# A change to a kernel

A Trainium2 kernel in raw Bass. Each change is traced through the code before it is run; then its result is given, and at the end why.

## The inputs

From the reference program:

~~~python
kernel_name = 'mk_sandwich_d1_jaxref_r8_332a55'
_drawn_inputs = setup_inputs
def setup_inputs(seed: int=0):
    np.random.seed(seed)
    _w = jnp.asarray
    def _L0_attn_setup():
        import jax, jax.numpy as jnp
        import numpy as np
        B, L, H, N2 = (8, 256, 128, 32)
        def s4_kernel(log_dt, C_re, C_im, log_A_re, A_im, L):
            dt = jnp.exp(log_dt)
            C = C_re + 1j * C_im
            A = -jnp.exp(log_A_re) + 1j * A_im
            dtA = A * dt[:, None]
            Ck = C * (jnp.exp(dtA) - 1.0) / A
            K = jnp.exp(dtA[:, :, None] * jnp.arange(L, dtype=jnp.float32))
            return 2.0 * jnp.einsum('hn,hnl->hl', Ck, K).real
        key = jax.random.key(seed)
        ks = jax.random.split(key, 8)
        return {'x': jax.random.normal(ks[0], (B, L, H), dtype=jnp.float32), 'log_dt': jax.random.uniform(ks[1], (H,), dtype=jnp.float32) * (np.log(0.1) - np.log(0.001)) + np.log(0.001), 'C_re': jax.random.normal(ks[2], (H, N2), dtype=jnp.float32), 'C_im': jax.random.normal(ks[3], (H, N2), dtype=jnp.float32), 'log_A_re': jax.random.normal(ks[4], (H, N2), dtype=jnp.float32), 'A_im': jnp.ones((H, N2), dtype=jnp.float32), 'D': jax.random.normal(ks[5], (H,), dtype=jnp.float32), 'W': jax.random.normal(ks[6], (2 * H, H), dtype=jnp.float32) * (1.0 / np.sqrt(H)), 'b': jax.random.normal(ks[7], (2 * H,), dtype=jnp.float32) * 0.01}
    _L0_attn_in = _L0_attn_setup()
    def _L0_ffn_setup():
        import jax, jax.numpy as jnp
        import numpy as np
        DIM = 128
        HIDDEN = 384
        SCALE = 1.0 / 127.0
        def _dequant(w_int, dtype):
            return w_int.astype(dtype) * jnp.asarray(SCALE, dtype)
        key = jax.random.key(seed)
        k_x, k_g, k_u, k_d = jax.random.split(key, 4)
        x = jax.random.normal(k_x, (4, 256, DIM), dtype=jnp.float32)
        w_gate = jax.random.randint(k_g, (HIDDEN, DIM), -127, 128, dtype=jnp.int32)
        w_up = jax.random.randint(k_u, (HIDDEN, DIM), -127, 128, dtype=jnp.int32)
        w_down = jax.random.randint(k_d, (DIM, HIDDEN), -127, 128, dtype=jnp.int32)
        return {'x': x, 'w_gate': w_gate, 'w_up': w_up, 'w_down': w_down}
    _L0_ffn_in = _L0_ffn_setup()
    _d = {'L0_attn_x': _L0_attn_in['x'], 'L0_attn_log_dt': _L0_attn_in['log_dt'], 'L0_attn_C_re': _L0_attn_in['C_re'], 'L0_attn_C_im': _L0_attn_in['C_im'], 'L0_attn_log_A_re': _L0_attn_in['log_A_re'], 'L0_attn_A_im': _L0_attn_in['A_im'], 'L0_attn_D': _L0_attn_in['D'], 'L0_attn_W': _L0_attn_in['W'], 'L0_attn_b': _L0_attn_in['b'], 'L0_ffn_w_gate': _L0_ffn_in['w_gate'], 'L0_ffn_w_up': _L0_ffn_in['w_up'], 'L0_ffn_w_down': _L0_ffn_in['w_down']}
    _x0 = _d['L0_attn_x']
    _d['L0_attn_x'] = jax.random.normal(jax.random.fold_in(jax.random.key(seed), 1), (8, 512, 128), dtype=_x0.dtype)
    del _x0
    return _d
def setup_inputs(seed=0):
    import zlib
    import numpy as np
    out = dict(_drawn_inputs(seed))
    spreads = {'L0_attn_A_im': (1.0, 0.2)}
    factors = {'L0_attn_b': 8.0}
    for name, (base, spread) in spreads.items():
        noise = np.random.default_rng([zlib.crc32(name.encode()), seed]).standard_normal(out[name].shape)
        drawn = base * np.exp(spread * noise) if base else spread * noise
        out[name] = jnp.asarray(drawn.astype(out[name].dtype))
    for name, factor in factors.items():
        out[name] = (out[name] * factor).astype(out[name].dtype)
    return out
~~~

## The kernel

This version passes the check below. Parts that the changes do not touch are left out, as marked.

~~~python
from contextlib import ExitStack
import numpy as np
import concourse.bass as bass
from concourse import mybir
B, L, H, N2 = 8, 512, 128, 32
HID = 384
P = 128
M = L // 2
MT = M // P
F = L
FT = F // P
T = L // P
J = HID // P
HQ = H // 2
NR = 32
NA = L // NR
NA1 = NA + 1
PAIR = 2
EPS = 1e-5
SCALE = 1.0 / 127.0
ROUND = 1.5 * 2.0**23
TWO_PI = 6.283185
UNIT = T * H
# ... lines 24 to 29 left out
def shape_constants():
    m, f = np.arange(M), np.arange(F)
    angle = np.pi * np.outer(2 * m + 1, 2 * f + 1) / (4.0 * L)
    trig = np.stack([np.cos(angle), np.sin(angle)])
    fwd = trig.reshape(2, MT, P, F).transpose(2, 0, 1, 3).reshape(P, -1)
# ... lines 35 to 45 stand in the diff
    es = ExitStack()
    with es:
        def sb(name, shape, dt=F32):
            return es.enter_context(nc.sbuf_tensor(name, shape, dt))
        def sem(name):
            return es.enter_context(nc.semaphore(name))
        x_tok = sb("x_tok", [P, B, T, H])
        u_tok = sb("u_tok", [P, B, T, H])
        fold = sb("fold", [P, 2, MT, B, H])
        spec = sb("spec", [P, 2, FT, B, H])
# ... lines 56 to 63 stand in the diff
        w_out = sb("w_out", [H, 2 * H])
        bias3 = sb("bias3", [3, 2 * H])
        parts3 = sb("parts3", [3, 3])
        bias_b = sb("bias_b", [3, 3, 2 * H], BF16)
        ones3 = sb("ones3", [3, P], BF16)
        w_int = sb("w_int", [P, 3 * HID], I32)
        w_ffn = sb("w_ffn", [P, 3 * HID])
        half_neg = sb("half_neg", [P, PAIR * T])
        eps_t = sb("eps_t", [P, PAIR * T])
        zero_t = sb("zero_t", [P, PAIR * T])
        held = sb("held", [P, 1])
        small = sb("small", [P, 19, HQ])
        st = sb("st", [P, 2, PAIR * T, 6])
        mv = sb("mv", [P, 2, PAIR * T, 2])
        rs = sb("rs", [P, 2, PAIR * T])
        nb = sb("nb", [P, 2, PAIR * T])
        st3 = sb("st3", [P, 2, T, 6])
        mv3 = sb("mv3", [P, 2, T, 2])
        rs3 = sb("rs3", [P, 2, T])
        nb3 = sb("nb3", [P, 2, T])
        vh = sb("vh", [P, 2, L], F32R)
        vl = sb("vl", [P, 2, L], F32R)
        wh = sb("wh", [P, 2 * HID], F32R)
        wl = sb("wl", [P, 2 * HID], F32R)
        GA, GB = HQ * NA1, HQ * NR
        pool_a = sb("pool_a", [P, 2 * GA + 2 * GA + GA])
        mag_a = pool_a[:, 0:GA].rearrange("p (h k) -> p h k", h=HQ)
        t_a = pool_a[:, GA:2 * GA]
        u_a = pool_a[:, GA:3 * GA].rearrange("p (v k) -> p v k", v=2)
        k_a = pool_a[:, 3 * GA:5 * GA].rearrange("p (v k) -> p v k", v=2)
        ypre = pool_a[:, 0:2 * L].rearrange("p (s l) -> p s l", s=2)
        yact = pool_a[:, 2 * L:4 * L].rearrange("p (s l) -> p s l", s=2)
        th = pool_a[:, 4 * L:6 * L].rearrange("p (s t h) -> p s t h", s=2, t=T)
        tbuf = pool_a[:, 6 * L:8 * L].rearrange("p (s t h) -> p s t h", s=2, t=T)
        odd = pool_a[:, 8 * L:9 * L].rearrange("p (s m) -> p s m", s=2)
        pool_b = sb("pool_b", [P, 3 * GB])
        mag_b, t_b, k_b = (pool_b[:, GB * k:GB * (k + 1)] for k in range(3))
        yspec = pool_b[:, 0:4 * UNIT].rearrange("p (s c f h) -> p s c f h", s=2, c=2, f=FT)
        term = pool_b[:, 4 * UNIT:8 * UNIT].rearrange("p (s c f h) -> p s c f h", s=2, c=2, f=FT)
        term_p = pool_b[:, 8 * UNIT:10 * UNIT].rearrange("p (c f h) -> p c f h", c=2, f=FT)
        bias_w = pool_b[0:3, 10 * UNIT:12 * UNIT].rearrange("p (k o) -> p k o", k=4)
        pool_c = sb("pool_c", [P, 3 * GB])
        b_mat = pool_c[:, 0:GB].rearrange("p (h r) -> p h r", h=HQ)
        p_mat = pool_c[:, GB:2 * GB].rearrange("p (h k) -> p h k", h=HQ)
        k2s = pool_c[0:2 * NA, 2 * GB:3 * GB].rearrange("p (h r) -> p h r", h=HQ)
# ... lines 109 to 115 stand in the diff
        bank = [es.enter_context(nc.psum_tensor(f"bank{i}", [P, 512], F32)) for i in range(8)]
        ssm_in, gen_in, fwd_in, inv_in, misc_in, ffn_in, setup_p, bias_step = (sem(n) for n in "ssm_in gen_in fwd_in inv_in misc_in ffn_in setup_p bias_step".split())
        bias_ready, w_half, ffn_w, ffn_wh, ffn_wl, g_exp, g_rate, g_arg_a = (sem(n) for n in "bias_ready w_half ffn_w ffn_wh ffn_wl g_exp g_rate g_arg_a".split())
# ... lines 119 to 125 stand in the diff
        x1_done, bn3, mv3_s, step3, rs3_s, v_done, vt_done, vh_done = (sem(n) for n in "x1_done bn3 mv3_s step3 rs3_s v_done vt_done vh_done".split())
        vl_done, gu_done, silu_done, h_done, dn_done, bn4, mv4, step4 = (sem(n) for n in "vl_done gu_done silu_done h_done dn_done bn4 mv4 step4".split())
        rs4, w4_done, o_done, stored = (sem(n) for n in "rs4 w4_done o_done stored".split())
        x_in = [sem(f"x_in{j}") for j in range(B // PAIR)]
        pow_a, pow_b = gen[:, 0:NA1], gen[:, NA1:NA1 + NR]
        PH = NA1 + NR
        def rows(ap, n):
            return ap.unsqueeze(1).to_broadcast([P, n, ap.shape[1]])
        def cols(ap, n):
            return ap.unsqueeze(2).to_broadcast([P, ap.shape[1], n])
        def seq(ap, b):
            return ap[:, bass.ds(b, 1), :, :].rearrange("p a t h -> p (a t) h")
        def tile_of(ap, b, t):
# ... lines 139 to 144 stand in the diff
            with eng.Fori(lo // 2, hi // 2) as k:
                step(2 * k, 0)
                step(2 * k + 1, 1)
        block = es.enter_context(nc.Block())
        @block.sync
        def _(sp):
# ... lines 151 to 169 stand in the diff
                sp.dma_start(od[:, bass.ds(i, 1)], x_tok[:, bass.ds(i, 1)]).then_inc(stored, 16)
            sp.wait_ge(stored, 16 * B)
        @block.gpsimd
        def _(pool):
            tt = nc.gpsimd.tensor_tensor
# ... lines 175 to 179 left out
            def rstd(n, mean_var, rs_, nb_, step, done):
                k = rs_.shape[1]
                tt(rs_, mean_var[:, :, 1], eps_t[:, 0:k], ALU.add).then_inc(step, 1)
                pool.wait_ge(step, 3 * n + 1)
                tt(rs_, rs_, half_neg[:, 0:k], ALU.pow).then_inc(step, 1)
                pool.wait_ge(step, 3 * n + 2)
                tt(nb_, mean_var[:, :, 0], rs_, ALU.mult).then_inc(step, 1)
                pool.wait_ge(step, 3 * n + 3)
# ... lines 188 to 196 stand in the diff
                    for c, op in ((0, ALU.add), (1, ALU.subtract)):
                        last = tt(fold[:, c, mt, bass.ds(PAIR * j, PAIR), :], u_tok[:, bass.ds(PAIR * j, PAIR), MT + mt, :],
                                  u_tok[:, bass.ds(PAIR * j, PAIR), mt, :], op)
                last.then_inc(fold_ready, 1)
            sm = [small[:, k] for k in range(19)]
            g_, w_, cr, ci = sm[0], ssm[:, 1], ssm[:, 2], ssm[:, 3]
            count = [0]
            def s_op(out, a, b, op):
                count[0] += 1
                tt(out, a, b, op).then_inc(g_sm, 1)
            def s_wait():
# ... lines 208 to 214 stand in the diff
            s_op(sm[9], ci, w_, ALU.mult)
            s_op(sm[10], cr, w_, ALU.mult)
            s_op(sm[11], ci, g_, ALU.mult)
            s_wait()
            s_op(sm[12], sm[6], sm[7], ALU.add)
# ... lines 220 to 233 stand in the diff
            s_op(sm[5], er, sin_a[:, 0, :, NA], ALU.mult)
            s_wait()
            nc.gpsimd.tensor_scalar(sm[4], sm[4], -1.0, None, ALU.add).then_inc(g_sm, 1)
            count[0] += 1
            s_wait()
            s_op(sm[6], sm[14], sm[4], ALU.mult)
            s_op(sm[7], sm[15], sm[5], ALU.mult)
            s_op(sm[8], sm[14], sm[5], ALU.mult)
            s_op(sm[9], sm[15], sm[4], ALU.mult)
# ... lines 243 to 255 stand in the diff
                    pool.wait_ge(eo_done, i - 1)
                else:
                    pool.wait_ge(fwd_out, FT)
                if past(i, 1):
                    pool.wait_ge(im_done, i)
                tt(term_p[:, 0], spectrum(0, i), kspec[:, 1], ALU.mult).then_inc(terms_p, 1)
                tt(term_p[:, 1], spectrum(1, i), kspec[:, 0], ALU.mult).then_inc(terms_p, 1)
                pool.wait_ge(terms_p, 2 * i + 2)
                tt(yspec[:, s, 1], term_p[:, 0], term_p[:, 1], ALU.add).then_inc(im_done, 1)
            def rstd2(i, s):
                pool.wait_ge(mv2_s, i + 1)
                rstd(i, mv[:, s, 0:T], rs[:, s, 0:T], nb[:, s, 0:T], step2, rs2)
            def rstd3(i, s):
                pool.wait_ge(mv3_s, i + 1)
                rstd(i, mv3[:, s], rs3[:, s], nb3[:, s], step3, rs3_s)
            def rstd4(i, s):
# ... lines 272 to 286 stand in the diff
            rstd3(0, 0)
            rstd3(1, 1)
            rstd2(B - 2, 0)
            rstd2(B - 1, 1)
# ... lines 291 to 298 left out
            rstd4(B - 1, 1)
        @block.scalar
        def _(act):
            a = nc.scalar.activation
# ... lines 303 to 313 stand in the diff
                n = rs_.shape[1]
                for t in range(n):
                    last = a(dst(t), src(t), ACT.Identity, scale=rs_[:, t:t + 1], bias=nb_[:, t:t + 1])
                last.then_inc(done, 1)
# ... lines 318 to 362 stand in the diff
                    act.wait_ge(y_done, i - 1)
                a(odd[:, s], bank[s][:, M:2 * M], ACT.Copy).then_inc(odd_out, 1)
            def gelu(i, s):
                act.wait_ge(y_done, i + 1)
                if past(i, 2):
                    act.wait_ge(z_done, i - 1)
                a(yact[:, s], ypre[:, s], ACT.Gelu).then_inc(gelu_done, 1)
            def tanh(i, s):
                act.wait_ge(z_done, i + 1)
                if past(i, 2):
                    act.wait_ge(t_done, i - 1)
                for k in range(2):
                    g = bank[2 + 2 * s + k][:].rearrange("p (t o) -> p t o", t=2)[:, :, H:2 * H]
                    last = a(th[:, s, 2 * k:2 * k + 2, :], g, ACT.Tanh, scale=0.5)
                last.then_inc(tanh_done, 1)
            def norm2(i, s):
                act.wait_ge(rs2, i + 1)
                normalise(lambda t: tbuf[:, s, t], lambda t: tbuf[:, s, t], rs[:, s, 0:T], nb[:, s, 0:T], w2_done)
            def norm3(i, s):
                act.wait_ge(rs3_s, i + 1)
                if past(i, 2):
                    act.wait_ge(vt_done, i - 1)
                normalise(lambda t: tile_of(x_tok, i, t), lambda t: vbuf[:, s, t], rs3[:, s], nb3[:, s], v_done)
            def norm4(i, s):
                act.wait_ge(rs4, i + 1)
                if past(i, 2):
                    act.wait_ge(o_done, i - 1)
                normalise(lambda t: bank[4 + s][:, H * t:H * t + H], lambda t: tbuf[:, s, t], rs[:, s, 0:T], nb[:, s, 0:T], w4_done)
            def v_high(i, s):
                act.wait_ge(vt_done, i + 1)
                if past(i, 2):
                    act.wait_ge(gu_done, J * i - J)
                a(vh[:, s], bank[6 + s][:], ACT.Copy).then_inc(vh_done, 1)
            def silu(i, s, j):
# ... lines 397 to 399 left out
                if past(n, 2):
                    act.wait_ge(h_done, n - 1)
                a(sg[:, r], bank[2 * r][:], ACT.Silu).then_inc(silu_done, 1)
            def step(i, s, older=True):
                odd_copy(i, s)
                gelu(i, s)
                tanh(i - 1, 1 - s)
                if older:
# ... lines 408 to 414 stand in the diff
            step(B - 1, 1)
            v_high(0, 0)
            norm2(B - 2, 0)
            silu(0, 0, 0)
# ... lines 419 to 439 left out
        def _(dve):
            tt, ts, stt = nc.vector.tensor_tensor, nc.vector.tensor_scalar, nc.vector.scalar_tensor_tensor
            def moments(n, src, st_, mv_, bn, done):
                k = st_.shape[1]
                for t in range(k):
                    nc.vector.bn_stats(st_[:, t, :], src(t)).then_inc(bn, 1)
                dve.wait_ge(bn, n + k)
                nc.vector.memset(held[:], 0.0)
                for t in range(k):
# ... lines 449 to 483 stand in the diff
            dve.wait_ge(g_ck, 2)
            ts(small[:, 8], small[:, 16], gen[:, PH + 1:PH + 2], None, ALU.mult).then_inc(g_uv, 1)
            ts(small[:, 9], small[:, 16], gen[:, PH + 3:PH + 4], None, ALU.mult).then_inc(g_uv, 1)
            dve.wait_ge(g_uv, 4)
            stt(small[:, 10], small[:, 17], gen[:, PH + 3:PH + 4], small[:, 8], ALU.mult, ALU.add).then_inc(g_uv, 1)
            stt(small[:, 11], small[:, 17], gen[:, PH + 2:PH + 3], small[:, 9], ALU.mult, ALU.add).then_inc(g_uv, 1)
            dve.wait_ge(g_uv, 6)
            for v, c in ((1, 10), (0, 11)):
                tt(sin_a[:, v, :, 0:NA], sin_a[:, v, :, 0:NA], cols(small[:, c, :], NA), ALU.mult).then_inc(g_uv, 1)
            dve.wait_ge(g_uv, 8)
            dve.wait_ge(g_zero, 1)
# ... lines 495 to 511 stand in the diff
            for q in range(2):
                high = kqv[:, q, NA // 2:NA, :]
# ... lines 514 to 543 stand in the diff
                tt(yspec[:, s, 0], term[:, s, 0], term[:, s, 1], ALU.subtract).then_inc(re_done, 1)
            def unfold(i, s):
                dve.wait_ge(odd_out, i + 1)
                if past(i, 2):
                    dve.wait_ge(gelu_done, i - 1)
                tt(ypre[:, s, M:L], bank[s][:, 0:M], odd[:, s], ALU.add)
                tt(ypre[:, s, 0:M], bank[s][:, 0:M], odd[:, s], ALU.subtract).then_inc(y_done, 1)
            def gated(i, s):
                dve.wait_ge(tanh_done, i + 1)
                if past(i, 2):
                    dve.wait_ge(x1_done, i - 1)
                for k in range(2):
                    a_ = bank[2 + 2 * s + k][:].rearrange("p (t o) -> p t o", t=2)[:, :, 0:H]
                    last = stt(tbuf[:, s, 2 * k:2 * k + 2, :], th[:, s, 2 * k:2 * k + 2, :], 1.0, a_, ALU.add, ALU.mult)
                last.then_inc(t_done, 1)
            def add_u(i, s):
                dve.wait_ge(t_done, i + 1)
                tt(tbuf[:, s], tbuf[:, s], seq(u_tok, i), ALU.add).then_inc(tu_done, 1)
            def moments2(i, s):
                dve.wait_ge(tu_done, i + 1)
                moments(T * i, lambda t: tbuf[:, s, t], st[:, s, 0:T], mv[:, s, 0:T], bn2, mv2_s)
            def add_x(i, s):
                dve.wait_ge(w2_done, i + 1)
                tt(seq(x_tok, i), seq(x_tok, i), tbuf[:, s], ALU.add).then_inc(x1_done, 1)
            def moments3(i, s):
                dve.wait_ge(x1_done, i + 1)
                moments(T * i, lambda t: tile_of(x_tok, i, t), st3[:, s], mv3[:, s], bn3, mv3_s)
            def v_low(i, s):
                dve.wait_ge(vh_done, i + 1)
                tt(vl[:, s], bank[6 + s][:], vh[:, s].bitcast(F32), ALU.subtract).then_inc(vl_done, 1)
            def hidden(i, s, j):
# ... lines 575 to 577 left out
                if j == 0 and past(i, 2):
                    dve.wait_ge(dn_done, i - 1)
                tt(hb[:, s, j], sg[:, r], bank[2 * r + 1][:], ALU.mult).then_inc(h_done, 1)
            def moments4(i, s):
                dve.wait_ge(dn_done, i + 1)
                moments(T * i, lambda t: bank[4 + s][:, H * t:H * t + H], st[:, s, 0:T], mv[:, s, 0:T], bn4, mv4)
            def add_out(i, s):
                dve.wait_ge(w4_done, i + 1)
                tt(seq(x_tok, i), seq(x_tok, i), tbuf[:, s], ALU.add).then_inc(o_done, 1)
# ... lines 587 to 591 left out
                add_u(i - 1, 1 - s)
                moments2(i - 1, 1 - s)
                if older:
                    add_x(i - 2, s)
# ... lines 596 to 603 stand in the diff
            moments3(1, 1)
            step(B - 1, 1, more=False)
            v_low(0, 0)
# ... lines 607 to 634 left out
        def _(pe):
            mm = nc.tensor.matmul
            pe.wait_ge(fwd_in, 16)
# ... lines 638 to 655 stand in the diff
                last = mm(bank[4 + h // 16][0:2 * NA, NR * (h % 16):NR * (h % 16) + NR], p_mat[:, h, :], b_mat[:, h, :],
                          start=True, stop=True)
                if h % 16 == 15:
                    last.then_inc(k2_done, 1)
            pe.wait_ge(misc_in, 96)
            pe.wait_ge(k2_out, 4)
# ... lines 662 to 670 stand in the diff
                    for q in range(2):
                        n = (c * MT + mt) * 2 + q
# ... lines 673 to 695 stand in the diff
                    for ft in range(FT):
                        last = mm(bank[s][:, M * c:M * c + M], yspec[:, s, c, ft, :], inv[:, c, ft, :],
                                  start=(ft == 0), stop=(ft == FT - 1))
                last.then_inc(eo_done, 1)
            def linear(i, s):
                pe.wait_ge(gelu_done, i + 1)
                if past(i, 2):
                    pe.wait_ge(t_done, i - 1)
                for t in range(T):
                    o = bank[2 + 2 * s + t // 2][:, 2 * H * (t % 2):2 * H * (t % 2) + 2 * H]
                    mm(o, ones3[:], bias_b[:, 2], start=True, stop=False)
                    last = mm(o, yact[:, s, P * t:P * t + P], w_out[:], start=False, stop=True)
                last.then_inc(z_done, 1)
            def turn_v(i, s):
                pe.wait_ge(v_done, i + 1)
                if past(i, 2):
                    pe.wait_ge(vl_done, i - 1)
                for t in range(T):
                    last = nc.tensor.transpose(bank[6 + s][:, P * t:P * t + P], vbuf[:, s, t, :], ident[:])
                last.then_inc(vt_done, 1)
            def gate_up(i, s, j):
# ... lines 717 to 720 left out
                if past(n, 2):
                    pe.wait_ge(h_done, n - 1)
                for k in range(2):
                    o = slice(HID * k + P * j, HID * k + P * j + P)
                    mm(bank[2 * r + k][:], wh[:, o], vh[:, s, :], start=True, stop=False)
                    mm(bank[2 * r + k][:], wh[:, o], vl[:, s, :], start=False, stop=False)
                    last = mm(bank[2 * r + k][:], wl[:, o], vh[:, s, :], start=False, stop=True)
                last.then_inc(gu_done, 1)
            def down(i, s):
                pe.wait_ge(h_done, J * i + J)
                if past(i, 2):
                    pe.wait_ge(w4_done, i - 1)
                for t in range(T):
                    for j in range(J):
                        last = mm(bank[4 + s][:, H * t:H * t + H], hb[:, s, j, P * t:P * t + P],
                                  w_ffn[:, 2 * HID + H * j:2 * HID + H * j + H], start=(j == 0), stop=(j == J - 1))
# ... lines 737 to 743 stand in the diff
            def step(i, s):
# ... lines 745 to 750 stand in the diff
            step(B - 2, 0)
            turn_v(0, 0)
            pe.wait_ge(y_done, B)
# ... lines 754 to 771 left out
def kernel(L0_attn_x, L0_attn_log_dt, L0_attn_C_re, L0_attn_C_im, L0_attn_log_A_re, L0_attn_A_im, L0_attn_D,
# ... lines 773 to 775 left out
    def spread(p):
        q = np.asarray(p).reshape(2, HQ, N2).transpose(0, 2, 1)
        return np.stack([q, q], axis=1).reshape(P, HQ)
    x = np.asarray(L0_attn_x)
    log_dt = np.broadcast_to(np.asarray(L0_attn_log_dt)[:, None], (H, N2))
    arrays = {
        "x": np.concatenate([x[:, M - 1::-1], x[:, M:]], axis=1),
        "ssm": np.concatenate([spread(p) for p in (L0_attn_log_A_re, L0_attn_A_im, L0_attn_C_re, L0_attn_C_im, log_dt)], axis=1),
        "d": np.asarray(L0_attn_D).reshape(2, HQ).T,
        "w": np.asarray(L0_attn_W).T,
# ... lines 786 to 797 left out
~~~

## The check

Each version is built for the chip and then run in the instruction-level simulator with its race detector on. The run must end, and the outputs must be finite and agree with the reference within bounds. A version can fail by a data race, a semaphore race, a deadlock, NaN or inf, wrong values, a read of memory that it has not written, or a refusal by the build. The simulator fills memory that was never written with NaN and refuses most reads of bytes that still belong to an earlier tile.

## Change 1, to the kernel above

~~~diff
--- before.py
+++ after.py
@@ -35,11 +35,11 @@
     inv = trig.transpose(0, 2, 1).reshape(2, FT, P, M).transpose(2, 0, 1, 3).reshape(P, -1)
     turn = np.pi * (2 * f + 1) * (L - 1) / (4.0 * L)
     c0, s0 = np.cos(turn) / L, np.sin(turn) / L
-    rot = np.stack([c0, s0]).reshape(2, FT, P).transpose(2, 0, 1).reshape(P, -1)
+    rot = np.stack([c0, s0, -s0]).reshape(3, FT, P).transpose(2, 0, 1).reshape(P, -1)
     powers = np.concatenate([NR * np.arange(NA), [1], np.arange(NR)])
     is_re = ((np.arange(P) // N2) % 2 == 0)[:, None]
     signs = [is_re * 2.0, is_re * -2.0, ~is_re * -2.0]
-    gen = np.concatenate([np.tile(powers, (P, 1)), np.where(is_re, 0.25, 0.0), *signs], axis=1)
+    gen = np.concatenate([np.tile(powers, (P, 1)), np.where(is_re, 0.25, 0.0), *signs, np.full((P, 1), np.pi / 2)], axis=1)
     out = {"fwd": fwd, "inv": inv, "rot": rot, "gen": gen, "ident": np.eye(P), "parts3": np.eye(3)}
     return {k: np.ascontiguousarray(v, dtype=np.float32) for k, v in out.items()}
 def build(nc, d):
@@ -56,8 +56,8 @@
         kspec = sb("kspec", [P, 2, FT, H])
         fwd = sb("fwd", [P, 2, MT, F])
         inv = sb("inv", [P, 2, FT, M])
-        rot = sb("rot", [P, 2, FT])
-        gen = sb("gen", [P, NA1 + NR + 4])
+        rot = sb("rot", [P, 3, FT])
+        gen = sb("gen", [P, NA1 + NR + 5])
         ident = sb("ident", [P, P])
         ssm = sb("ssm", [P, 5, HQ])
         d_col = sb("d_col", [HQ, 2])
@@ -109,7 +109,6 @@
         kq = pool_c[0:HQ, 0:2 * L]
         kfold = pool_c[0:HQ, 2 * L:4 * L].rearrange("p (c q m) -> p c q m", c=2, q=2)
         kfold_t = pool_c[:, 4 * L:5 * L].rearrange("p (c t h) -> p c t h", c=2, t=MT)
-        rot_t = pool_c[:, 6 * L:8 * L].rearrange("p (c f h) -> p c f h", c=2, f=FT)
         vbuf = pool_c[:, 0:2 * UNIT].rearrange("p (s t h) -> p s t h", s=2, t=T)
         sg = pool_c[:, 2 * UNIT:4 * UNIT].rearrange("p (s l) -> p s l", s=2)
         hb = pool_c[:, 4 * UNIT:10 * UNIT].rearrange("p (s j l) -> p s j l", s=2, j=J)
@@ -119,7 +118,7 @@
         g_arg_b, g_mag_a, g_mag_b, g_ta, g_tb, g_tb_phase, g_ua, g_ka = (sem(n) for n in "g_arg_b g_mag_a g_mag_b g_ta g_tb g_tb_phase g_ua g_ka".split())
         g_fa, g_kb, g_fb, g_sin_a, g_sin_b, g_uv, g_sm, g_recip = (sem(n) for n in "g_fa g_kb g_fb g_sin_a g_sin_b g_uv g_sm g_recip".split())
         g_ck, g_b, g_pp, g_zero, k2_done, k2_out, kq_done, kq_out = (sem(n) for n in "g_ck g_b g_pp g_zero k2_done k2_out kq_done kq_out".split())
-        kd_added, k_folded, kt_done, kt_out, kf_done, kr_turned, ks_turned, k_ready, ln1_bn = (sem(n) for n in "kd_added k_folded kt_done kt_out kf_done kr_turned ks_turned k_ready ln1_bn".split())
+        kd_added, k_folded, kt_done, kt_out, kf_done, kr_turned, k_ready, ln1_bn = (sem(n) for n in "kd_added k_folded kt_done kt_out kf_done kr_turned k_ready ln1_bn".split())
         ln1_mv, ln1_step, ln1_rs, u_ready, fold_ready, fwd_done, fwd_out, terms = (sem(n) for n in "ln1_mv ln1_step ln1_rs u_ready fold_ready fwd_done fwd_out terms".split())
         re_done, terms_p, im_done, eo_done, odd_out, y_done, gelu_done, z_done = (sem(n) for n in "re_done terms_p im_done eo_done odd_out y_done gelu_done z_done".split())
         tanh_done, t_done, tu_done, bn2, mv2_s, step2, rs2, w2_done = (sem(n) for n in "tanh_done t_done tu_done bn2 mv2_s step2 rs2 w2_done".split())
@@ -139,6 +138,8 @@
             return ap[:, bass.ds(b, 1), t, :].rearrange("p a h -> p (a h)")
         def spectrum(c, b):
             return spec[:, c, :, bass.ds(b, 1), :].rearrange("p f a h -> p (f a) h")
+        def fwd_bank(j, ft):
+            return ft if j < 2 else 4 + ft
         def past(i, n):
             return not isinstance(i, int) or i >= n
         def unit_steps(eng, lo, hi, step):
@@ -151,19 +152,22 @@
             sp.dma_start(ssm[:], d["ssm"].rearrange("p (k h) -> p k h", k=5)).then_inc(ssm_in, 16)
             sp.dma_start(gen[:], d["gen"]).then_inc(gen_in, 16)
             xd = d["x"].rearrange("b (t p) h -> p b t h", p=P)
-            for j in range(B // PAIR):
+            def load_x(j):
                 for b in range(PAIR * j, PAIR * j + PAIR):
                     sp.dma_start(x_tok[:, b], xd[:, b]).then_inc(x_in[j], 16)
-                if j == 0:
-                    sp.dma_start(fwd[:], d["fwd"].rearrange("p (c t f) -> p c t f", c=2, t=MT)).then_inc(fwd_in, 16)
+            load_x(0)
+            sp.dma_start(fwd[:], d["fwd"].rearrange("p (c t f) -> p c t f", c=2, t=MT)).then_inc(fwd_in, 16)
+            load_x(1)
+            sp.dma_start(bias3[:], d["b"]).then_inc(misc_in, 16)
+            sp.dma_start(parts3[:], d["parts3"]).then_inc(misc_in, 16)
             sp.dma_start(ident[:], d["ident"]).then_inc(misc_in, 16)
-            sp.dma_start(rot[:], d["rot"].rearrange("p (c t) -> p c t", c=2)).then_inc(misc_in, 16)
+            sp.dma_start(rot[:], d["rot"].rearrange("p (c t) -> p c t", c=3)).then_inc(misc_in, 16)
             sp.dma_start(d_col[:], d["d"]).then_inc(misc_in, 16)
             sp.dma_start(w_out[:], d["w"]).then_inc(misc_in, 16)
-            sp.dma_start(bias3[:], d["b"]).then_inc(misc_in, 16)
-            sp.dma_start(parts3[:], d["parts3"]).then_inc(misc_in, 16)
+            load_x(2)
+            sp.dma_start(w_int[:], d["ffn"]).then_inc(ffn_in, 16)
+            load_x(3)
             sp.dma_start(inv[:], d["inv"].rearrange("p (c t m) -> p c t m", c=2, t=FT)).then_inc(inv_in, 16)
-            sp.dma_start(w_int[:], d["ffn"]).then_inc(ffn_in, 16)
             od = d["out"].rearrange("b (t p) h -> p b t h", p=P)
             with sp.Fori(0, B) as i:
                 sp.wait_ge(o_done, i + 1)
@@ -188,9 +192,9 @@
                 tt(nb_, zero_t[:, 0:k], nb_, ALU.subtract).then_inc(done, 1)
             def ln1_rstd(j):
                 pool.wait_ge(ln1_mv, j + 1)
-                if past(j, 1):
-                    pool.wait_ge(u_ready, j)
-                rstd(j, mv[:, 0], rs[:, 0], nb[:, 0], ln1_step, ln1_rs)
+                if j >= 2:
+                    pool.wait_ge(u_ready, j - 1)
+                rstd(j, mv[:, j % 2], rs[:, j % 2], nb[:, j % 2], ln1_step, ln1_rs)
             def ln1_fold(j):
                 pool.wait_ge(u_ready, j + 1)
                 for mt in range(MT):
@@ -208,7 +212,7 @@
                 pool.wait_ge(g_sm, count[0])
             pool.wait_ge(gen_in, 16)
             pool.wait_ge(g_rate, 2)
-            tt(mag_a, cols(sm[2], NA1), rows(pow_a, HQ), ALU.mult).then_inc(g_arg_a, 1)
+            tt(mag_b.rearrange("p (h r) -> p h r", h=HQ), cols(sm[2], NR), rows(pow_b, HQ), ALU.mult).then_inc(g_arg_b, 1)
             s_op(sm[6], g_, g_, ALU.mult)
             s_op(sm[7], w_, w_, ALU.mult)
             s_op(sm[8], cr, g_, ALU.mult)
@@ -220,14 +224,12 @@
             s_op(sm[14], sm[9], sm[8], ALU.subtract)
             s_op(sm[15], sm[10], sm[11], ALU.add)
             s_wait()
-            ln1_rstd(0)
             pool.wait_ge(g_recip, 1)
             s_op(sm[14], sm[14], sm[13], ALU.mult)
             s_op(sm[15], sm[15], sm[13], ALU.mult)
-            ln1_fold(0)
-            ln1_rstd(1)
+            ln1_rstd(0)
             pool.wait_ge(g_mag_a, 1)
-            pool.wait_ge(g_sin_a, 1)
+            pool.wait_ge(g_sin_a, 2)
             er = mag_a[:, :, NA]
             sin_a = k_a.rearrange("p v (h k) -> p v h k", h=HQ)
             s_op(sm[4], er, sin_a[:, 1, :, NA], ALU.mult)
@@ -243,13 +245,18 @@
             s_wait()
             tt(sm[16], sm[6], sm[7], ALU.add).then_inc(g_ck, 1)
             tt(sm[17], sm[8], sm[9], ALU.subtract).then_inc(g_ck, 1)
+            ln1_fold(0)
             pool.wait_ge(g_mag_b, 1)
             pool.wait_ge(g_sin_b, 1)
             tt(b_mat, mag_b.rearrange("p (h r) -> p h r", h=HQ), k_b.rearrange("p (h r) -> p h r", h=HQ), ALU.mult).then_inc(g_b, 1)
+            ln1_rstd(1)
+            ln1_rstd(2)
+            pool.wait_ge(ffn_w, 1)
+            pool.wait_ge(ffn_wh, 1)
+            tt(wl[:], w_ffn[:, 0:2 * HID], wh[:].bitcast(F32), ALU.subtract).then_inc(ffn_wl, 1)
             ln1_fold(1)
-            with pool.Fori(2, 4) as j:
-                ln1_rstd(j)
-                ln1_fold(j)
+            ln1_fold(2)
+            ln1_rstd(3)
             def product(i, s):
                 pool.wait_ge(k_ready, 2)
                 if past(i, 2):
@@ -272,15 +279,16 @@
                 pool.wait_ge(mv4, i + 1)
                 rstd(i, mv[:, s, 0:T], rs[:, s, 0:T], nb[:, s, 0:T], step4, rs4)
             product(0, 0)
-            pool.wait_ge(ffn_w, 1)
-            pool.wait_ge(ffn_wh, 1)
-            tt(wl[:], w_ffn[:, 0:2 * HID], wh[:].bitcast(F32), ALU.subtract).then_inc(ffn_wl, 1)
             product(1, 1)
+            ln1_fold(3)
+            pool.wait_ge(fwd_out, 2 * FT)
             product(2, 0)
             def step(i, s):
                 rstd2(i - 2, s)
                 product(i + 2, s)
             product(3, 1)
+            pool.wait_ge(fwd_out, FT * (B // PAIR))
+            pool.wait_ge(u_ready, B // PAIR)
             unit_steps(pool, 2, B - 2, step)
             rstd2(B - 4, 0)
             rstd2(B - 3, 1)
@@ -303,11 +311,11 @@
             act.wait_ge(ssm_in, 16)
             a(small[:, 0], ssm[:, 0], ACT.Exp).then_inc(g_exp, 1)
             a(small[:, 1], ssm[:, 4], ACT.Exp).then_inc(g_exp, 1)
+            act.wait_ge(g_arg_a, 1)
+            a(mag_a, mag_a, ACT.Exp).then_inc(g_mag_a, 1)
             act.wait_ge(gen_in, 16)
             act.wait_ge(g_tb, 1)
             a(t_b, t_b, ACT.Identity, bias=gen[:, PH:PH + 1]).then_inc(g_tb_phase, 1)
-            act.wait_ge(g_arg_a, 1)
-            a(mag_a, mag_a, ACT.Exp).then_inc(g_mag_a, 1)
             act.wait_ge(g_arg_b, 1)
             a(mag_b, mag_b, ACT.Exp).then_inc(g_mag_b, 1)
             def normalise(src, dst, rs_, nb_, done):
@@ -318,45 +326,35 @@
             def ln1_norm(j):
                 act.wait_ge(ln1_rs, j + 1)
                 normalise(lambda n: tile_of(x_tok, PAIR * j + n // T, n % T), lambda n: tile_of(u_tok, PAIR * j + n // T, n % T),
-                          rs[:, 0], nb[:, 0], u_ready)
+                          rs[:, j % 2], nb[:, j % 2], u_ready)
             def evacuate(j):
                 for ft in range(FT):
                     act.wait_ge(fwd_done, FT * j + ft + 1)
-                    a(spec[:, :, ft, PAIR * j:PAIR * j + PAIR, :], bank[ft][:].rearrange("p (c b h) -> p c b h", c=2, b=PAIR),
+                    a(spec[:, :, ft, PAIR * j:PAIR * j + PAIR, :], bank[fwd_bank(j, ft)][:].rearrange("p (c b h) -> p c b h", c=2, b=PAIR),
                       ACT.Copy).then_inc(fwd_out, 1)
+            act.wait_ge(g_fa, 2)
+            a(k_a[:, 0], k_a[:, 0], ACT.Sin, scale=TWO_PI).then_inc(g_sin_a, 1)
+            a(k_a[:, 1], k_a[:, 1], ACT.Sin, scale=-TWO_PI, bias=gen[:, PH + 4:PH + 5]).then_inc(g_sin_a, 1)
             ln1_norm(0)
-            act.wait_ge(g_fa, 1)
-            a(k_a, k_a, ACT.Sin, scale=TWO_PI).then_inc(g_sin_a, 1)
             act.wait_ge(g_fb, 1)
             a(k_b, k_b, ACT.Sin, scale=TWO_PI).then_inc(g_sin_b, 1)
-            ln1_norm(1)
-            evacuate(0)
-            ln1_norm(2)
-            ln1_norm(3)
-            evacuate(1)
-            for n in range(4):
-                act.wait_ge(k2_done, n + 1)
-                a(k2s[:, 16 * n:16 * n + 16, :], bank[4 + n][0:2 * NA, :].rearrange("p (h r) -> p h r", h=16),
-                  ACT.Copy).then_inc(k2_out, 1)
-            act.wait_ge(kq_done, 1)
-            for n in range(2):
-                last = a(kq[:, L * n:L * n + L], bank[4 + n][0:HQ, :], ACT.Copy)
-            last.then_inc(kq_out, 1)
-            act.wait_ge(kt_done, 1)
-            a(kfold_t.rearrange("p c t h -> p (c t h)"), bank[6][:], ACT.Copy).then_inc(kt_out, 1)
-            evacuate(2)
-            act.wait_ge(kf_done, 1)
             act.wait_ge(misc_in, 96)
-            for c in range(2):
-                for ft in range(FT):
-                    last = a(rot_t[:, c, ft], bank[7][:, H * ft:H * ft + H], ACT.Copy, scale=rot[:, 1 - c, ft:ft + 1])
-                last.then_inc(ks_turned, 1)
-            evacuate(3)
             a(w_out[:, 0:H], w_out[:, 0:H], ACT.Copy, scale=0.5).then_inc(w_half, 1)
             act.wait_ge(ffn_in, 16)
             a(w_ffn[:], w_int[:], ACT.Copy, scale=SCALE).then_inc(ffn_w, 1)
             act.wait_ge(ffn_w, 1)
             a(wh[:], w_ffn[:, 0:2 * HID], ACT.Copy).then_inc(ffn_wh, 1)
+            evacuate(0)
+            for n in range(2):
+                act.wait_ge(k2_done, n + 1)
+                a(k2s[:, 16 * n:16 * n + 16, :], bank[4 + n][0:2 * NA, :].rearrange("p (h r) -> p h r", h=16),
+                  ACT.Copy).then_inc(k2_out, 1)
+            ln1_norm(1)
+            ln1_norm(2)
+            act.wait_ge(kt_done, 1)
+            a(kfold_t.rearrange("p c t h -> p (c t h)"), bank[6][:], ACT.Copy).then_inc(kt_out, 1)
+            evacuate(1)
+            ln1_norm(3)
             def odd_copy(i, s):
                 act.wait_ge(eo_done, i + 1)
                 if past(i, 2):
@@ -408,7 +406,9 @@
                     norm2(i - 2, s)
             odd_copy(0, 0)
             gelu(0, 0)
+            evacuate(2)
             step(1, 1, older=False)
+            evacuate(3)
             unit_steps(act, 2, B - 2, step)
             step(B - 2, 0)
             norm3(0, 0)
@@ -449,35 +449,33 @@
                     last = nc.vector.bn_aggr(mv_[:, t, :], st_[:, t, :])
                 last.then_inc(done, 1)
             def ln1_moments(j):
-                if past(j, 1):
-                    dve.wait_ge(ln1_rs, j)
-                moments(PAIR * T * j, lambda n: tile_of(x_tok, PAIR * j + n // T, n % T), st[:, 0], mv[:, 0], ln1_bn, ln1_mv)
+                dve.wait_ge(x_in[j], 16 * PAIR)
+                if j >= 2:
+                    dve.wait_ge(ln1_rs, j - 1)
+                moments(PAIR * T * j, lambda n: tile_of(x_tok, PAIR * j + n // T, n % T), st[:, j % 2], mv[:, j % 2], ln1_bn, ln1_mv)
             dve.wait_ge(g_exp, 2)
             stt(small[:, 2], small[:, 0], -1.0, small[:, 1], ALU.mult, ALU.mult).then_inc(g_rate, 1)
             stt(small[:, 3], ssm[:, 1], float(1 / (2 * np.pi)), small[:, 1], ALU.mult, ALU.mult).then_inc(g_rate, 1)
             dve.wait_ge(g_rate, 2)
             dve.wait_ge(gen_in, 16)
+            tt(mag_a, cols(small[:, 2, :], NA1), rows(pow_a, HQ), ALU.mult).then_inc(g_arg_a, 1)
             tt(t_b.rearrange("p (h r) -> p h r", h=HQ), cols(small[:, 3, :], NR), rows(pow_b, HQ), ALU.mult).then_inc(g_tb, 1)
+            ln1_moments(0)
+            dve.wait_ge(g_sm, 7)
+            nc.vector.reciprocal(small[:, 13], small[:, 12]).then_inc(g_recip, 1)
             tt(t_a.rearrange("p (h k) -> p h k", h=HQ), cols(small[:, 3, :], NA1), rows(pow_a, HQ), ALU.mult).then_inc(g_ta, 1)
-            dve.wait_ge(x_in[0], 32)
-            ln1_moments(0)
-            tt(mag_b.rearrange("p (h r) -> p h r", h=HQ), cols(small[:, 2, :], NR), rows(pow_b, HQ), ALU.mult).then_inc(g_arg_b, 1)
             dve.wait_ge(g_ta, 1)
-            ts(u_a[:, 1], t_a, 0.25, None, ALU.add).then_inc(g_ua, 1)
-            dve.wait_ge(g_sm, 8)
-            nc.vector.reciprocal(small[:, 13], small[:, 12]).then_inc(g_recip, 1)
-            dve.wait_ge(g_ua, 1)
-            ts(k_a, u_a, ROUND, -ROUND, ALU.add, ALU.add).then_inc(g_ka, 1)
+            ts(k_a[:, 1], t_a, ROUND, -ROUND, ALU.add, ALU.add).then_inc(g_ka, 1)
             dve.wait_ge(g_ka, 1)
-            tt(k_a, u_a, k_a, ALU.subtract).then_inc(g_fa, 1)
+            tt(k_a[:, 0], t_a, k_a[:, 1], ALU.subtract).then_inc(g_fa, 1)
+            dve.wait_ge(g_fa, 1)
+            stt(k_a[:, 1], k_a[:, 0], -1.0, k_a[:, 0], ALU.mult, ALU.max).then_inc(g_fa, 1)
             dve.wait_ge(g_tb_phase, 1)
             ts(k_b, t_b, ROUND, -ROUND, ALU.add, ALU.add).then_inc(g_kb, 1)
             dve.wait_ge(g_kb, 1)
             tt(k_b, t_b, k_b, ALU.subtract).then_inc(g_fb, 1)
-            dve.wait_ge(x_in[1], 32)
-            ln1_moments(1)
             dve.wait_ge(g_mag_a, 1)
-            dve.wait_ge(g_sin_a, 1)
+            dve.wait_ge(g_sin_a, 2)
             sin_a = k_a.rearrange("p v (h k) -> p v h k", h=HQ)
             for v in range(2):
                 tt(sin_a[:, v, :, 0:NA], mag_a[:, :, 0:NA], sin_a[:, v, :, 0:NA], ALU.mult).then_inc(g_uv, 1)
@@ -495,17 +493,32 @@
             for q in range(2):
                 pp = slice(64 * q, 64 * q + 64)
                 tt(p_mat[pp, :, NA * q:NA * q + NA], sin_a[pp, 0, :, 0:NA], sin_a[pp, 1, :, 0:NA], ALU.add).then_inc(g_pp, 1)
-            dve.wait_ge(x_in[2], 32)
+            ln1_moments(1)
             ln1_moments(2)
-            dve.wait_ge(x_in[3], 32)
-            ln1_moments(3)
             dve.wait_ge(misc_in, 96)
             bcount = [0]
             def b_op(ins):
                 bcount[0] += 1
                 ins.then_inc(bias_step, 1)
                 dve.wait_ge(bias_step, bcount[0])
-            dve.wait_ge(kq_out, 1)
+            dve.wait_ge(g_b, 1)
+            b_op(ts(bias3[:, 0:H], bias3[:, 0:H], 0.5, None, ALU.mult))
+            b_op(nc.vector.tensor_copy(bias_b[:, 0], bias3[:]))
+            b_op(tt(bias_w[:, 0], bias3[:], bias_b[:, 0], ALU.subtract))
+            b_op(nc.vector.tensor_copy(bias_b[:, 1], bias_w[:, 0]))
+            for n in range(2, 4):
+                dve.wait_ge(k2_done, n + 1)
+                nc.vector.tensor_copy(k2s[:, 16 * n:16 * n + 16, :],
+                                      bank[4 + n][0:2 * NA, :].rearrange("p (h r) -> p h r", h=16)).then_inc(k2_out, 1)
+            b_op(tt(bias_w[:, 1], bias_w[:, 0], bias_b[:, 1], ALU.subtract))
+            b_op(ts(bias_w[:, 2], bias3[:], parts3[:, 0:1], None, ALU.mult))
+            b_op(stt(bias_w[:, 3], bias_w[:, 0], parts3[:, 1:2], bias_w[:, 2], ALU.mult, ALU.add))
+            b_op(stt(bias_w[:, 2], bias_w[:, 1], parts3[:, 2:3], bias_w[:, 3], ALU.mult, ALU.add))
+            nc.vector.tensor_copy(bias_b[:, 2], bias_w[:, 2]).then_inc(bias_ready, 1)
+            for n in range(2):
+                dve.wait_ge(kq_done, n + 1)
+                nc.vector.tensor_copy(kq[:, L * n:L * n + L], bank[4 + n][0:HQ, :]).then_inc(kq_out, 1)
+            dve.wait_ge(kq_out, 2)
             kqv = kq.rearrange("p (r q a) -> p q a r", r=NR, q=2)
             tt(kq[:, 0:2 * NA:NA], kq[:, 0:2 * NA:NA], d_col[:], ALU.add).then_inc(kd_added, 1)
             dve.wait_ge(kd_added, 1)
@@ -514,30 +527,23 @@
                 low = kqv[:, q, 0:NA // 2, :][:, ::-1, ::-1]
                 for c, op in ((0, ALU.add), (1, ALU.subtract)):
                     tt(kfold[:, c, q].rearrange("p (a r) -> p a r", r=NR), high, low, op).then_inc(k_folded, 1)
-            b_op(ts(bias3[:, 0:H], bias3[:, 0:H], 0.5, None, ALU.mult))
-            b_op(nc.vector.tensor_copy(bias_b[:, 0], bias3[:]))
-            b_op(tt(bias_w[:, 0], bias3[:], bias_b[:, 0], ALU.subtract))
-            b_op(nc.vector.tensor_copy(bias_b[:, 1], bias_w[:, 0]))
-            b_op(tt(bias_w[:, 1], bias_w[:, 0], bias_b[:, 1], ALU.subtract))
-            b_op(ts(bias_w[:, 2], bias3[:], parts3[:, 0:1], None, ALU.mult))
-            b_op(stt(bias_w[:, 3], bias_w[:, 0], parts3[:, 1:2], bias_w[:, 2], ALU.mult, ALU.add))
-            b_op(stt(bias_w[:, 2], bias_w[:, 1], parts3[:, 2:3], bias_w[:, 3], ALU.mult, ALU.add))
-            nc.vector.tensor_copy(bias_b[:, 2], bias_w[:, 2]).then_inc(bias_ready, 1)
+            ln1_moments(3)
             dve.wait_ge(kf_done, 1)
             for c in range(2):
                 tt(kspec[:, c], bank[4][:].rearrange("p (f h) -> p f h", f=FT), cols(rot[:, c], H), ALU.mult).then_inc(kr_turned, 1)
-            for c, op in ((0, ALU.subtract), (1, ALU.add)):
+            dve.wait_ge(kf_done, 2)
+            for c, k in ((0, 2), (1, 0)):
                 dve.wait_ge(kr_turned, c + 1)
-                dve.wait_ge(ks_turned, c + 1)
-                tt(kspec[:, c], kspec[:, c], rot_t[:, c], op).then_inc(k_ready, 1)
+                for ft in range(FT):
+                    last = stt(kspec[:, c, ft], bank[7][:, H * ft:H * ft + H], rot[:, k, ft:ft + 1], kspec[:, c, ft],
+                               ALU.mult, ALU.add)
+                last.then_inc(k_ready, 1)
             def product(i, s):
                 if past(i, 2):
                     dve.wait_ge(eo_done, i - 1)
                 else:
                     dve.wait_ge(fwd_out, FT)
                     dve.wait_ge(k_ready, 2)
-                if isinstance(i, int) and i == 2:
-                    dve.wait_ge(fwd_out, FT * (B // PAIR))
                 tt(term[:, s, 0], spectrum(0, i), kspec[:, 0], ALU.mult).then_inc(terms, 1)
                 tt(term[:, s, 1], spectrum(1, i), kspec[:, 1], ALU.mult).then_inc(terms, 1)
                 dve.wait_ge(terms, 2 * i + 2)
@@ -596,8 +602,10 @@
             product(0, 0)
             product(1, 1)
             unfold(0, 0)
+            dve.wait_ge(fwd_out, 2 * FT)
             product(2, 0)
             step(1, 1, older=False)
+            dve.wait_ge(fwd_out, FT * (B // PAIR))
             unit_steps(dve, 2, B - 2, step)
             step(B - 2, 0, more=False)
             moments3(0, 0)
@@ -638,18 +646,21 @@
             def forward(j, ft):
                 if ft == 0:
                     pe.wait_ge(fold_ready, j + 1)
-                if j:
-                    pe.wait_ge(fwd_out, FT * (j - 1) + ft + 1)
+                if j == 1:
+                    pe.wait_ge(fwd_out, ft + 1)
+                if j == 2:
+                    pe.wait_ge(k_ready, 2)
+                    pe.wait_ge(kt_out, 1)
+                if j == 3:
+                    pe.wait_ge(fwd_out, 2 * FT + ft + 1)
                 for c in range(2):
                     for mt in range(MT):
-                        last = mm(bank[ft][:, PAIR * H * c:PAIR * H * (c + 1)], fwd[:, c, mt, P * ft:P * ft + P],
+                        last = mm(bank[fwd_bank(j, ft)][:, PAIR * H * c:PAIR * H * (c + 1)], fwd[:, c, mt, P * ft:P * ft + P],
                                   fold[:, c, mt, PAIR * j:PAIR * j + PAIR, :].rearrange("p b h -> p (b h)"),
                                   start=(mt == 0), stop=(mt == MT - 1))
                 last.then_inc(fwd_done, 1)
             for ft in range(FT):
                 forward(0, ft)
-            for ft in range(FT):
-                forward(1, ft)
             pe.wait_ge(g_b, 1)
             pe.wait_ge(g_pp, 2)
             for h in range(HQ):
@@ -662,9 +673,8 @@
             for r in range(NR):
                 last = nc.tensor.transpose(bank[4 + r // 16][0:HQ, 2 * NA * (r % 16):2 * NA * (r % 16) + 2 * NA],
                                            k2s[:, :, r], ident[0:2 * NA, 0:2 * NA])
-            last.then_inc(kq_done, 1)
-            forward(2, 0)
-            forward(2, 1)
+                if r % 16 == 15:
+                    last.then_inc(kq_done, 1)
             pe.wait_ge(k_folded, 4)
             for c in range(2):
                 for mt in range(MT):
@@ -673,23 +683,21 @@
                         last = nc.tensor.transpose(bank[6][:, HQ * n:HQ * n + HQ], kfold[:, c, q, P * mt:P * mt + P],
                                                    ident[0:HQ, 0:HQ])
             last.then_inc(kt_done, 1)
-            forward(2, 2)
             pe.wait_ge(kt_out, 1)
             for c in range(2):
                 for ft in range(FT):
                     for mt in range(MT):
                         last = mm(bank[4 + 3 * c][:, H * ft:H * ft + H], fwd[:, c, mt, P * ft:P * ft + P], kfold_t[:, c, mt, :],
                                   start=(mt == 0), stop=(mt == MT - 1))
-            last.then_inc(kf_done, 1)
-            forward(2, 3)
+                last.then_inc(kf_done, 1)
             for ft in range(FT):
-                forward(3, ft)
+                forward(1, ft)
             def inverse(i, s):
                 pe.wait_ge(re_done, i + 1)
                 if past(i, 2):
                     pe.wait_ge(y_done, i - 1)
                 else:
-                    pe.wait_ge(fwd_out, FT * (B // PAIR) - FT + i + 1)
+                    pe.wait_ge(fwd_out, FT + i + 1)
                 for c in range(2):
                     if c == 1:
                         pe.wait_ge(im_done, i + 1)
@@ -737,7 +745,9 @@
                 last.then_inc(dn_done, 1)
             pe.wait_ge(inv_in, 16)
             inverse(0, 0)
-            pe.wait_ge(fwd_out, FT * (B // PAIR))
+            for ft in range(FT):
+                forward(2, ft)
+            pe.wait_ge(fwd_out, 2 * FT)
             pe.wait_ge(bias_ready, 1)
             pe.wait_ge(w_half, 1)
             pe.wait_ge(setup_p, 4)
@@ -745,6 +755,9 @@
                 inverse(i + 1, 1 - s)
                 linear(i, s)
             step(0, 0)
+            for ft in range(FT):
+                forward(3, ft)
+            pe.wait_ge(fwd_out, 4 * FT)
             step(1, 1)
             unit_steps(pe, 2, B - 2, step)
             pe.wait_ge(ffn_wl, 1)
~~~

### Trace

1. The hunks in order.
   - Constants: `rot` gains a third plane `-s0`; `gen` gains a column of pi/2.
   - Buffers: `rot` becomes [P,3,4], `gen` 54 columns; `rot_t` and `ks_turned` go.
   - `fwd_bank`: pairs 0 and 1 use banks 0-3, pairs 2 and 3 use banks 4-7.
   - SP: loads reordered.
   - Pool: `rs`, `nb`, `mv` alternate by `j % 2`; Pool makes `mag_b`; folds and rstds move, the Fori goes, `fwd_out` waits are added.
   - ACT: Sin is split, evacuations move, two `k2s` copies and `kq` leave it.
   - DVE: makes `mag_a`, |f| for the cosine, two `k2s` copies, `kq`, and turns `kspec` with stt.
   - PE: `forward(1)` to `forward(3)` move; `kq_done` and `kf_done` count to 2.

2. Constants and space. 16+1+32 powers, one phase, three signs and pi/2 give 54, and PH+4 = 53 is the last column. `rot` is 3·4 = 12 columns and the DMA uses `c=3`. The allocations sum, per partition, to 122496 bytes through `small`, 137792 through `wl`, then 21760+24576+24576, giving 208704. Usable space is about 208 KiB = 212992, so it fits. The DRAM declarations are left out.

3. Loads. `misc_in` still takes six DMAs, 96, and every waiter asks for 96. Each `x_in[j]` takes two, and `ln1_moments` waits for 32. SP waits for nothing before the stores.

4. Sine and cosine. `k_a[:, 1]` holds round(t), `k_a[:, 0]` becomes f = t - round(t), and `g_fa` 1 is waited before stt overwrites plane 1 with max(-f, f). ACT waits for `g_fa` 2. Plane 1 then becomes sin(pi/2 - 2pi|f|) = cos(2pi f), its argument within ±pi/2. Both Sins increment `g_sin_a`, and Pool and DVE wait for 2. `gen` is awaited on ACT before its bias columns are read. Values match.

5. `mag_a` now comes from DVE after `g_rate` 2 and `gen_in`; ACT waits `g_arg_a`. `mag_b` comes from Pool after the same two waits; ACT waits `g_arg_b`. Does `g_sm` 7 cover `sm[12]`? Six ops run (sm6 to sm11), `s_wait` holds at 6, and `sm[12]` is the seventh increment, with sm14 and sm15 eighth and ninth on the same queue, which is strict FIFO. The value 7 belongs to `sm[12]`; the old 8 was one later.

6. Layer-norm buffers. `moments(2)` rewrites `mv[:,0]` after `ln1_rs` 1, so rstd(0) has read it. rstd(2) rewrites `rs[:,0]` after `u_ready` 1, so norm(0) has finished. For j=3 the values are `ln1_rs` 2 and `u_ready` 2, slot 1. Could `moments2(0,0)` overwrite `mv[:,0]` before rstd(2) reads it? It follows `tu_done`, hence `tanh(0)`, and ACT had passed `ln1_norm(2)`, which waits `ln1_rs` 3. Slot 1 in `moments2(1,1)` comes after DVE's `fwd_out` 16, which needs fold(3) and thus rstd(3). Pool also waits `u_ready` 4 before its `rstd2` loop. Ordered.

7. Bias scratch. `bias_w` is `pool_b` 5120:6144, inside `k_b` (4096:6144), read by Pool's `b_mat`. The bias ops now run earlier, but `dve.wait_ge(g_b, 1)` stands before them. `yspec` and `term` come later still, and `term_p` ends at 5120.

8. Kernel path on PSUM. k2 fills banks 4-7, one `k2_done` each. ACT copies 4 and 5, DVE copies 6 and 7, both adding to `k2_out`; the only wait is for the full 4, so no partial count can mislead. The kq transposes write bank 4 (first `kq_done`), then bank 5, and DVE reads bank 4 while PE is on 5: separate banks. `kq` lies over `b_mat`, whose matmuls finished before `kq_done`. kt uses bank 6, freed by `k2_out` 4. kf c=0 writes bank 4 after `kt_out`, which descends from `k_folded` and so from the kq copies; c=1 writes bank 7. DVE reads bank 4 at `kf_done` 1 and bank 7 at `kf_done` 2. `kfold_t` overlaps `p_mat`, already consumed.

9. Turn. Old: kspec0 - s0·bank7 and kspec1 + c0·bank7. New: plane 2 (-s0) with add, plane 0 (c0) with add. stt has one PSUM tensor, one SBUF tensor and an SBUF pointer scalar, within the PSUM page's limit of one PSUM tensor input for VectorE. The four stts per c run after `kr_turned` c+1; `k_ready` is on the last, and the queue is FIFO.

10. Forward banks. `forward(1)` reuses bank ft after `fwd_out` ft+1. `inverse(0)` and `inverse(1)` use banks 0 and 1 after `fwd_out` 5 and 6, which are evacuations (1,0) and (1,1). `forward(2)` waits `k_ready` 2 (banks 4, 7, and 5 by DVE order) and `kt_out` (bank 6). `forward(3, ft)` waits 9+ft, the evacuation of (2,ft). `linear(0)` writes banks 2 and 3 after `fwd_out` 8; `linear(1)` writes 4 and 5 after 16. No bank is shared in time.

11. Spectra. Products 0 and 1 read pair 0 after `fwd_out` 4; products 2 and 3 read pair 1 after 8 on both DVE and Pool; the loops, from product 4, follow 16. No unevacuated spectrum is read. Evacuations 2 and 3 write other columns meanwhile.

12. Deadlock through startup. Pool reaches `b_mat` needing moments(0), the reciprocal, the Exps, norm(0) and the Sins, none of which waits for `g_b`, so DVE's `g_b` wait is met. ACT evacuates pair 0 and copies k2s 0,1; DVE copies 2,3; PE makes kq; DVE folds. ACT's norm(1) and norm(2) need moments 1 and 2, issued on DVE before `g_b`, and rstds Pool runs after `b_mat`. rstd(3) needs moments(3), after `k_folded`, with no wait on ACT's later work. wl's waits are met by ACT before `evacuate(0)`. `forward(1)` needs fold(1), after wl. Clear.

13. Deadlock through the first units. ACT runs `odd_copy(0)`, `gelu(0)`, `evacuate(2)`, step(1), `evacuate(3)`. PE runs `inverse(0)`, `forward(2)`, `inverse(1)`, `linear(0)`, `forward(3)`, then waits 16. ACT step(1) needs `eo_done` 2 and `z_done` 1, both from PE work before that wait, and `y_done` 2 from DVE's unfold(1). `forward(3)` needs fold(3), which Pool issues after products 0 and 1; these need only `k_ready`, `fwd_out` 4 and `terms_p`. DVE step(1) needs `eo_done` 2, `odd_out` 2 and `tanh_done` 1. Part of its body is left out; the printed calls close no cycle.

14. No fault was followed to a failure. The riskiest new access is `forward(2)` and `forward(3)` writing banks 4-7, just left by the kernel transform and soon taken by `linear(1)`; it is closed by `pe.wait_ge(k_ready, 2)`, `pe.wait_ge(kt_out, 1)` and `pe.wait_ge(fwd_out, 4 * FT)`. The forecast is a pass, with residual doubt over the left-out lines.

Verdict before the run: it passes the check (chance of passing: 87 in 100).

### Result

The version passed the check.

## Why change 1 passed

A near version failed with a data race:

~~~text
PsumBankConflict: PSUM bank conflict (core 0): DVE READ(bank7) and the earlier Activation READ(bank7) both use PSUM bank 7, partitions 0-31, and nothing orders them: the earlier instruction is Activation instruction #46 and engine DVE is only synchronized with Activation instructions through #42.
Prior Instruction I-565 : ACT Activation out=[dt.float32@pool_c_set+3456:[[6144, 128], [1, 128]]] in=[dt.float32@bank7_set+384:[[512, 128], [1, 128]], 0, dt.float32@rot_set+3:[[12, 128], [1, 1]], 0] func=ActivationFunctionType.Copy  update:S[ks_turned]++1
[cut]
~~~

From that version to this one:

~~~diff
--- before.py
+++ after.py
@@ -110,5 +110,4 @@
         kfold = pool_c[0:HQ, 2 * L:4 * L].rearrange("p (c q m) -> p c q m", c=2, q=2)
         kfold_t = pool_c[:, 4 * L:5 * L].rearrange("p (c t h) -> p c t h", c=2, t=MT)
-        rot_t = pool_c[:, 6 * L:7 * L].rearrange("p (f h) -> p f h", f=FT)
         vbuf = pool_c[:, 0:2 * UNIT].rearrange("p (s t h) -> p s t h", s=2, t=T)
         sg = pool_c[:, 2 * UNIT:4 * UNIT].rearrange("p (s l) -> p s l", s=2)
@@ -120,5 +119,5 @@
         g_fa, g_kb, g_fb, g_sin_a, g_sin_b, g_uv, g_sm, g_recip = (sem(n) for n in "g_fa g_kb g_fb g_sin_a g_sin_b g_uv g_sm g_recip".split())
         g_ck, g_b, g_pp, g_zero, k2_done, k2_out, kq_done, kq_out = (sem(n) for n in "g_ck g_b g_pp g_zero k2_done k2_out kq_done kq_out".split())
-        kd_added, k_folded, kt_done, kt_out, kf_done, kr_turned, ks_turned, k_ready, ln1_bn = (sem(n) for n in "kd_added k_folded kt_done kt_out kf_done kr_turned ks_turned k_ready ln1_bn".split())
+        kd_added, k_folded, kt_done, kt_out, kf_done, kr_turned, k_ready, ln1_bn = (sem(n) for n in "kd_added k_folded kt_done kt_out kf_done kr_turned k_ready ln1_bn".split())
         ln1_mv, ln1_step, ln1_rs, u_ready, fold_ready, fwd_done, fwd_out, terms = (sem(n) for n in "ln1_mv ln1_step ln1_rs u_ready fold_ready fwd_done fwd_out terms".split())
         re_done, terms_p, im_done, eo_done, odd_out, y_done, gelu_done, z_done = (sem(n) for n in "re_done terms_p im_done eo_done odd_out y_done gelu_done z_done".split())
@@ -355,8 +354,4 @@
             act.wait_ge(kt_done, 1)
             a(kfold_t.rearrange("p c t h -> p (c t h)"), bank[6][:], ACT.Copy).then_inc(kt_out, 1)
-            act.wait_ge(kf_done, 2)
-            for ft in range(FT):
-                last = a(rot_t[:, ft], bank[7][:, H * ft:H * ft + H], ACT.Copy, scale=rot[:, 0, ft:ft + 1])
-            last.then_inc(ks_turned, 1)
             evacuate(1)
             ln1_norm(3)
@@ -538,11 +533,10 @@
                 tt(kspec[:, c], bank[4][:].rearrange("p (f h) -> p f h", f=FT), cols(rot[:, c], H), ALU.mult).then_inc(kr_turned, 1)
             dve.wait_ge(kf_done, 2)
-            dve.wait_ge(kr_turned, 1)
-            for ft in range(FT):
-                last = stt(kspec[:, 0, ft], bank[7][:, H * ft:H * ft + H], rot[:, 2, ft:ft + 1], kspec[:, 0, ft], ALU.mult, ALU.add)
-            last.then_inc(k_ready, 1)
-            dve.wait_ge(kr_turned, 2)
-            dve.wait_ge(ks_turned, 1)
-            tt(kspec[:, 1], kspec[:, 1], rot_t, ALU.add).then_inc(k_ready, 1)
+            for c, k in ((0, 2), (1, 0)):
+                dve.wait_ge(kr_turned, c + 1)
+                for ft in range(FT):
+                    last = stt(kspec[:, c, ft], bank[7][:, H * ft:H * ft + H], rot[:, k, ft:ft + 1], kspec[:, c, ft],
+                               ALU.mult, ALU.add)
+                last.then_inc(k_ready, 1)
             def product(i, s):
                 if past(i, 2):
~~~

The place most easily broken is the turn of `kspec`, where bank 7 is read straight from PSUM. In this version one engine reads it: DVE waits `kf_done` 2, then runs `stt(kspec[:, c, ft], bank[7][:, H * ft:H * ft + H], rot[:, k, ft:ft + 1], ...)` for both c, four reads each. No ACT instruction in the printed code reads bank 7 for the turn, so two engines cannot meet there.

The near version let both engines go at `kf_done` 2: ACT copied bank 7 into `rot_t` while DVE ran its c=0 stt on bank 7, and DVE waited `ks_turned` only afterwards. The message names that pair, a DVE READ and an Activation READ of bank 7, partitions 0-31, unordered. The rule is in the message and on the skill's PSUM page: two engines on one bank and quadrant collide, reads against reads included.

In the kernel before the change only ACT read bank 7 there; DVE's `kspec` products read bank 4.

Bank 7 is next written by `forward(2)`, held by `pe.wait_ge(k_ready, 2)`, whose increments sit on DVE's last stt of each c.

On a chip. No chip run of this version is shown, and a pass in the simulator leaves that open.

The trace in hindsight. The forecast was right. Steps 8 to 10 decided it: DVE reads bank 7 at `kf_done` 2, and `forward(2)` waits `k_ready` 2. No step names the ACT-against-DVE read hazard outright, though the facts in step 8 exclude it.

Step 2's sum holds on a recount: 122496 bytes through `small`, and 122496 + 15296 + 21760 + 24576 + 24576 = 208704, below the 212992 quoted. The change itself adds 20 bytes, `rot` 16 and `gen` 4, and the pass settles that the build accepted it.

One clause of step 13 is false: Pool's products 0 and 1 do not need "only `k_ready`, `fwd_out` 4 and `terms_p`", since `product(1, 1)` also waits `im_done` 1. Pool's own `product(0, 0)` raises that count, so the conclusion stands.

Steps 2 and 13 rested partly on left-out lines; the pass settles step 13's doubt.

To carry over. When PSUM reads move between engines, list every engine that reads or writes the bank between its producer's semaphore and its next writer; by the skill's PSUM page two engines reading one bank and quadrant need an order too.
